# A change to a kernel

A Trainium2 kernel in Tile for eight cores. Each change is traced through the code before it is run; then its result is given, and at the end why.

## The reference

~~~python
import numpy as np
import jax
import jax.numpy as jnp
def _softmax(x, axis=-1):
    return jax.nn.softmax(x, axis=axis)
def _gelu(x):
    return jax.nn.gelu(x, approximate=True)
def _silu(x):
    return jax.nn.silu(x)
def _sigmoid(x):
    return jax.nn.sigmoid(x)
def _layernorm(x, axis=-1, eps=1e-05):
    m = jnp.mean(x, axis=axis, keepdims=True)
    v = jnp.var(x, axis=axis, keepdims=True)
    return (x - m) / jnp.sqrt(v + eps)
def _scatter_add(tgt, idx, src, axis=0):
    return tgt.at[idx].add(src)
def _segment_sum(src, seg, n):
    return jax.ops.segment_sum(src, seg, n)
kernel_name = 'mk_metaformer_d1_conv_nchw256_r4_142b62'
def setup_float32(seed: int=0):
    np.random.seed(seed)
    _w = jnp.asarray
    def _rec_inputs():
        import jax
        import jax.numpy as jnp
        _gk = jax.random.key(0)
        x = -0.0003929 + 0.9999 * jax.random.normal(jax.random.fold_in(_gk, 1), (16, 64, 32, 32), jnp.float32)
        return x
    x = _rec_inputs()
    def _L0_conv_setup():
        import jax, jax.numpy as jnp
        import numpy as np
        from jax import lax
        DN = ('NCHW', 'OHWI', 'NCHW')
        key = jax.random.key(0)
        k1, k2 = jax.random.split(key)
        N, C_IN, H, W, C_OUT, K = (16, 64, 32, 32, 64, 3)
        x = jax.random.normal(k1, (N, C_IN, H, W), dtype=jnp.float32)
        stdv = 1.0 / np.sqrt(C_IN * K * K)
        weight = jax.random.uniform(k2, (C_OUT, K, K, C_IN), dtype=jnp.float32, minval=-stdv, maxval=stdv)
        return {'x': x, 'weight': weight}
    _L0_conv_all = _L0_conv_setup()
    _L0_conv_in = {k: v for k, v in _L0_conv_all.items() if k in ('weight',)}
    del _L0_conv_all
    def _L0_ffn_setup():
        import math
        import jax, jax.numpy as jnp
        import numpy as np
        CAPACITY_FACTOR = 1.25
        TOP_K = 2
        LN_EPS = 1e-05
        def _layer_norm(x, gamma, beta):
            mu = jnp.mean(x, axis=-1, keepdims=True)
            var = jnp.var(x, axis=-1, keepdims=True)
            return (x - mu) * jax.lax.rsqrt(var + LN_EPS) * gamma + beta
        key = jax.random.key(0)
        ks = jax.random.split(key, 4)
        B, S, D, F, E = (8, 1024, 64, 128, 8)
        x = jax.random.normal(ks[0], (B, S, D), dtype=jnp.float32)
        Wr = jax.random.normal(ks[1], (D, E), dtype=jnp.float32) / np.sqrt(D)
        br = jnp.zeros((E,), jnp.float32)
        W1 = jax.random.normal(ks[2], (E, D, F), dtype=jnp.float32) / np.sqrt(D)
        b1 = jnp.zeros((E, F), jnp.float32)
        W2 = jax.random.normal(ks[3], (E, F, D), dtype=jnp.float32) / np.sqrt(F)
        b2 = jnp.zeros((E, D), jnp.float32)
        gamma = jnp.ones((D,), jnp.float32)
        beta = jnp.zeros((D,), jnp.float32)
        return {'x': x, 'Wr': Wr, 'br': br, 'W1': W1, 'b1': b1, 'W2': W2, 'b2': b2, 'gamma': gamma, 'beta': beta}
    _L0_ffn_all = _L0_ffn_setup()
    _L0_ffn_in = {k: v for k, v in _L0_ffn_all.items() if k in ('Wr', 'br', 'W1', 'b1', 'W2', 'b2', 'gamma', 'beta')}
    del _L0_ffn_all
    return {'x': x, 'L0_conv_weight': _L0_conv_in['weight'], 'L0_ffn_Wr': _L0_ffn_in['Wr'], 'L0_ffn_br': _L0_ffn_in['br'], 'L0_ffn_W1': _L0_ffn_in['W1'], 'L0_ffn_b1': _L0_ffn_in['b1'], 'L0_ffn_W2': _L0_ffn_in['W2'], 'L0_ffn_b2': _L0_ffn_in['b2'], 'L0_ffn_gamma': _L0_ffn_in['gamma'], 'L0_ffn_beta': _L0_ffn_in['beta']}
def reference_float32(x, L0_conv_weight, L0_ffn_Wr, L0_ffn_br, L0_ffn_W1, L0_ffn_b1, L0_ffn_W2, L0_ffn_b2, L0_ffn_gamma, L0_ffn_beta):
    import jax
    import jax.numpy as jnp
    def _L0_conv_ref(x, weight):
        import jax, jax.numpy as jnp
        import numpy as np
        from jax import lax
        DN = ('NCHW', 'OHWI', 'NCHW')
        xb = jnp.sign(x)
        wb = jnp.sign(weight)
        conv_sum = lax.conv_general_dilated(xb, wb, window_strides=(1, 1), padding=[(1, 1), (1, 1)], dimension_numbers=DN)
        xpad = jnp.pad(xb, ((0, 0), (0, 0), (0, 0), (1, 1)))
        xprod = xpad[..., :-2] * xpad[..., 1:-1] * xpad[..., 2:]
        wprod = jnp.prod(wb, axis=2)[:, :, None, :]
        conv_prod = lax.conv_general_dilated(xprod, wprod, window_strides=(1, 1), padding=[(1, 1), (0, 0)], dimension_numbers=DN)
        return 0.5 * (conv_sum - conv_prod)
    def _L0_ffn_ref(x, Wr, br, W1, b1, W2, b2, gamma, beta):
        import math
        import jax, jax.numpy as jnp
        import numpy as np
        CAPACITY_FACTOR = 1.25
        TOP_K = 2
        LN_EPS = 1e-05
        def _layer_norm(x, gamma, beta):
            mu = jnp.mean(x, axis=-1, keepdims=True)
            var = jnp.var(x, axis=-1, keepdims=True)
            return (x - mu) * jax.lax.rsqrt(var + LN_EPS) * gamma + beta
        B, S, D = x.shape
        E = Wr.shape[1]
        N = B * S
        K = TOP_K
        logits = jnp.mean(x, axis=1) @ Wr + br
        routing_weights = jax.nn.softmax(logits, axis=-1)
        capacity = float(math.ceil(N * CAPACITY_FACTOR / E))
        expected_loads = routing_weights.sum(axis=0) * (N / B)
        scale = jnp.where(expected_loads > capacity, capacity / expected_loads, 1.0)
        routing_weights = jax.nn.softmax(routing_weights * scale, axis=-1)
        rw_tok = jnp.broadcast_to(routing_weights[:, None, :], (B, S, E)).reshape(N, E)
        top_w, top_i = jax.lax.top_k(rw_tok, K)
        top_w = jax.nn.softmax(top_w, axis=-1)
        xf = x.reshape(N, D)
        h = jax.nn.gelu(jnp.einsum('nd,edf->enf', xf, W1) + b1[:, None, :], approximate=False)
        y = jnp.einsum('enf,efd->end', h, W2) + b2[:, None, :]
        w_dense = jnp.zeros((N, E), x.dtype).at[jnp.arange(N)[:, None], top_i].add(top_w)
        out = jnp.einsum('ne,end->nd', w_dense, y).reshape(B, S, D)
        out = _layer_norm(out + x, gamma, beta)
        return out
    def _gn(v, G=32, eps=1e-05):
        B_, C_, H_, W_ = v.shape
        g = v.reshape(B_, G, C_ // G, H_, W_)
        m = jnp.mean(g, axis=(2, 3, 4), keepdims=True)
        s = jnp.var(g, axis=(2, 3, 4), keepdims=True)
        return ((g - m) / jnp.sqrt(s + eps)).reshape(v.shape)
    def _ln_c(v, eps=1e-06):
        m = jnp.mean(v, axis=1, keepdims=True)
        s = jnp.var(v, axis=1, keepdims=True)
        return (v - m) / jnp.sqrt(s + eps)
    def _ln_t(v, eps=1e-05):
        m = jnp.mean(v, axis=-1, keepdims=True)
        s = jnp.var(v, axis=-1, keepdims=True)
        return (v - m) / jnp.sqrt(s + eps)
    def _to_tokens(v):
        B_, C_, H_, W_ = v.shape
        return v.reshape(B_, C_, H_ * W_).transpose(0, 2, 1)
    def _from_tokens(t, like):
        B_, C_, H_, W_ = like.shape
        return t.transpose(0, 2, 1).reshape(B_, C_, H_, W_)
    x = x + _L0_conv_ref(_ln_c(x), L0_conv_weight)
    t = _to_tokens(x)
    t = t + _L0_ffn_ref(_ln_t(t), L0_ffn_Wr, L0_ffn_br, L0_ffn_W1, L0_ffn_b1, L0_ffn_W2, L0_ffn_b2, L0_ffn_gamma, L0_ffn_beta)
    x = _from_tokens(t, x)
    return x
_drawn_inputs = setup_float32
def setup_float32(seed=0):
    import zlib
    import numpy as np
    out = dict(_drawn_inputs(seed))
    spreads = {'L0_ffn_br': (0.0, 0.1),
     'L0_ffn_b1': (0.0, 0.8),
     'L0_ffn_b2': (0.0, 0.8),
     'L0_ffn_gamma': (1.0, 0.6),
     'L0_ffn_beta': (0.0, 0.8)}
    factors = {'L0_ffn_Wr': 8.0}
    for name, (base, spread) in spreads.items():
        noise = np.random.default_rng([zlib.crc32(name.encode()), seed]).standard_normal(out[name].shape)
        drawn = base * np.exp(spread * noise) if base else spread * noise
        out[name] = jnp.asarray(drawn.astype(out[name].dtype))
    for name, factor in factors.items():
        out[name] = (out[name] * factor).astype(out[name].dtype)
    return out
def setup_inputs():
    return {k: jnp.asarray(v).astype(jnp.bfloat16) for k, v in setup_float32(0).items()}
def reference(**inputs):
    out = reference_float32(**{k: v.astype(jnp.float32) for k, v in inputs.items()})
    return jax.tree.map(lambda v: v.astype(jnp.bfloat16), out)
~~~

## The kernel

This version passes the check below.

~~~python
import concourse.bass as bass
import concourse.tile as tile
from concourse import mybir
from concourse.libnrt import PhysicalAddress, get_dma_mask_from_physical, logical_to_physical_core_id
F32 = mybir.dt.float32
BF = mybir.dt.bfloat16
I32 = mybir.dt.int32
U32 = mybir.dt.uint32
ACT = mybir.ActivationFunctionType
ALU = mybir.AluOpType
AX = mybir.AxisListType
ET = mybir.EngineType
GROUPS = [list(range(8))]
WARM = (19, 2, 3, 3, 4)
PIECES = [(0, 0, 256), (0, 256, 256), (1, 0, 256), (1, 256, 256)]
def input_shard_spec():
    return {"x": (("core_a", "core_b", "hbm"), None, None, None)}
def kernel(tc, ins, outs):
    nc = tc.nc
    out = outs[0]
    V, S, P, G = nc.vector, nc.scalar, nc.tensor, nc.gpsimd
    x_d = ins["x"][:, :, :, :].rearrange("n c h w -> (n c) (h w)")
    with tc.sbuf_pool(name="sb", bufs=1) as sb, tc.psum_pool(name="ps", bufs=1) as ps, tc.manual_schedule():
        uid = [0]
        def T(shape, dt, name):
            return sb.tile(shape, dt, name=name, tag=name)
        def PB(shape, dt, bank):
            uid[0] += 1
            return ps.tile(shape, dt, name=f"ps{uid[0]}", tag=f"ps{uid[0]}", offset=2048 * bank)
        half = lambda h: slice(64 * h, 64 * h + 64)
        xs = T([128, 1024], BF, "xs")
        wraw = T([64, 9, 64], BF, "wraw")
        w1z = [T([128, 8, 128], BF, f"w1z{h}") for h in range(2)]
        wr = T([128, 16], BF, "wr")
        gam = T([128, 1], BF, "gam")
        bet = T([1, 2, 64], BF, "bet")
        w2 = T([128, 8, 64], BF, "w2")
        b1r = T([8, 128], BF, "b1r")
        b2r = T([8, 64], BF, "b2r")
        brb = T([1, 2, 8], BF, "brb")
        rwall = T([8, 16], F32, "rwall")
        NP = len(PIECES)
        every = [T([128, 8, n], BF, f"every{k}") for k, (_, _, n) in enumerate(PIECES)]
        mine = [e[:, 0, :] for e in every]
        X0 = 17 * 32
        nc.scalar.dma_start(out=wraw[:], in_=ins["L0_conv_weight"][:, :, :, :].rearrange("o a b i -> o (a b) i"))
        nc.sync.dma_start(out=xs[:, 0:X0], in_=x_d[:, 0:X0])
        nc.sync.dma_start(out=xs[:, X0:1024], in_=x_d[:, X0:1024])
        S.preload_act_table_set("natural_log_exp_and_others")
        warm = T([128, 512], BF, "warm")
        V.memset(warm[:], 0.0)
        V.memset(wr[:], 0.0)
        for h in range(2):
            nc.sync.dma_start(out=wr[half(h), 8 * h:8 * h + 8], in_=ins["L0_ffn_Wr"][:, :])
        for h in range(2):
            nc.sync.dma_start(out=brb[:, h, :], in_=ins["L0_ffn_br"][:].unsqueeze(0))
        nc.sync.dma_start(out=w2[:], in_=ins["L0_ffn_W2"][:, :, :].rearrange("e f d -> f e d"))
        nc.sync.dma_start(out=b2r[:], in_=ins["L0_ffn_b2"][:, :])
        nc.sync.dma_start(out=b1r[:], in_=ins["L0_ffn_b1"][:, :])
        for h in range(2):
            nc.sync.dma_start(out=bet[:, h, :], in_=ins["L0_ffn_beta"][:].unsqueeze(0))
        for h in range(2):
            nc.sync.dma_start(out=w1z[h][half(h)], in_=ins["L0_ffn_W1"][:, :, :].rearrange("e d f -> d e f"))
        for h in range(2):
            nc.sync.dma_start(out=gam[half(h), :], in_=ins["L0_ffn_gamma"][:].unsqueeze(1))
        with tc.collective(replica_groups=GROUPS, shared_outs=[rwall[:], *[e[:] for e in every]], sems=1 + NP) as cc:
            ident = T([128, 128], BF, "ident")
            G.memset(ident[:], 0.0)
            G.affine_select(out=ident[:], in_=ident[:], compare_op=ALU.not_equal, fill=1.0, base=0,
                            pattern=[[-1, 128]], channel_multiplier=1)
            cneg = T([128, 128], BF, "cneg")
            V.memset(cneg[:], 0.0)
            for h in range(2):
                V.memset(cneg[half(h), half(h)], -1.0 / 64)
            bones = T([128, 2], BF, "bones")
            V.memset(bones[:], 0.0)
            for h in range(2):
                V.memset(bones[half(h), h:h + 1], 1.0 / 64)
            onesb = T([1, 512], BF, "onesb")
            V.memset(onesb[:], 1.0)
            onesf = T([1, 128], F32, "onesf")
            V.memset(onesf[:], 1.0)
            eps8 = T([1, 8], F32, "eps8")
            V.memset(eps8[:], 1e-5)
            capf = T([8, 128], F32, "capf")
            V.memset(capf[:], 1024.0 / 2560.0)
            cm = T([128, 128], BF, "cm")
            V.tensor_tensor(cm[:], cneg[:], ident[:], ALU.add)
            ci = T([64, 2, 2, 64], BF, "ci")
            for k in range(2):
                V.tensor_scalar(ci[:, k, 0], cm[:64, :64], 0.5 - k, None, ALU.mult)
                V.tensor_scalar(ci[:, k, 1], ident[:64, :64], 0.5 - k, None, ALU.mult)
            xb = T([128, 34, 34], BF, "xb")
            xp = T([128, 34, 32], BF, "xp")
            G.memset(xb[:, 0, :], 0.0)
            G.memset(xb[:, 33, :], 0.0)
            G.memset(xb[:, 1:33, 0:1], 0.0)
            G.memset(xb[:, 1:33, 33:34], 0.0)
            G.memset(xp[:, 0, :], 0.0)
            G.memset(xp[:, 33, :], 0.0)
            id38 = T([128, 128], BF, "id38")
            G.tensor_scalar(id38[:], ident[:], 0.375, None, ALU.mult)
            G.tensor_scalar(wr[:], wr[:], 1.0 / 1024, None, ALU.mult)
            for h in range(2):
                G.memset(w1z[h][half(1 - h)], 0.0)
            b2d = T([8, 2, 64], BF, "b2d")
            for h in range(2):
                G.tensor_copy(b2d[:, h, :], b2r[:])
            w2a = T([128, 8, 32], F32, "w2a")
            G.tensor_tensor(w2a[:], w2[:, :, 0:32], w2[:, :, 32:64], ALU.add)
            n = 16
            while n:
                G.tensor_tensor(w2a[:, :, 0:n], w2a[:, :, 0:n], w2a[:, :, n:2 * n], ALU.add)
                n //= 2
            w2m = T([128, 8], F32, "w2m")
            G.tensor_scalar(w2m[:], w2a[:, :, 0], 1.0 / 64, None, ALU.mult)
            w2c = T([128, 8, 64], BF, "w2c")
            G.tensor_tensor(w2c[:], w2[:], w2m[:].unsqueeze(2).broadcast_to([128, 8, 64]), ALU.subtract)
            gamf = T([128, 1], F32, "gamf")
            G.tensor_copy(gamf[:], gam[:])
            wm_ps = PB([128, 512], F32, 7)
            def busy(n, dst, cols=128):
                for _ in range(n):
                    P.matmul(dst[:, 0:cols], warm[:, 0:128], warm[:, 0:cols], start=True, stop=True)
            busy(WARM[0], wm_ps)
            sg = T([64, 12, 64], BF, "sg")
            gp = T([64, 9, 64], BF, "gp")
            sgv = sg[:, 0:9].rearrange("o (a b) i -> o a b i", a=3)
            p1 = T([128, 32, 32], BF, "p1")
            c_ps = [PB([128, 16, 32], F32, 4 + k) for k in range(2)]
            cv = [c[:].rearrange("p a b -> p (a b)") for c in c_ps]
            P.matmul(cv[0], cm[:], xs[:, 0:512], start=True, stop=True)
            P.matmul(cv[1][:, 0:32], cm[:], xs[:, 512:X0], start=True, stop=True)
            busy(WARM[1], wm_ps)
            P.matmul(cv[1][:, 32:512], cm[:], xs[:, X0:1024], start=True, stop=True)
            busy(WARM[2], wm_ps)
            S.activation(sg[:, 0:3], wraw[:, 0:3], ACT.Sign)
            V.tensor_scalar(gp[:, 3:9], wraw[:, 3:9], 0.0, None, ALU.is_gt)
            V.scalar_tensor_tensor(sg[:, 3:9], wraw[:, 3:9], 0.0, gp[:, 3:9], ALU.is_lt, ALU.subtract)
            S.activation(xb[:, 1:17, 1:33], c_ps[0][:], ACT.Sign)
            S.activation(xb[:, 17:18, 1:33], c_ps[1][:, 0:1, :], ACT.Sign)
            V.tensor_tensor(sg[:, 9:12], sgv[:, :, 0], sgv[:, :, 1], ALU.mult)
            V.tensor_tensor(sg[:, 9:12], sg[:, 9:12], sgv[:, :, 2], ALU.mult)
            wtc_ps = PB([128, 12, 64], F32, 0)
            wtr_ps = [PB([128, n, 64], F32, b) for n, b in ((8, 2), (4, 3))]
            wtc = T([128, 12, 64], BF, "wtc")
            wtr = T([128, 12, 64], BF, "wtr")
            def wtrans(dst, which, t):
                for f in range(2):
                    P.matmul(dst[half(f)], sg[:, t], ci[:, 1 if 3 <= t <= 9 else 0, which], start=True, stop=True)
            for t in range(12):
                wtrans(wtc_ps[:, t], 0, t)
            busy(WARM[3], wm_ps)
            V.tensor_copy(wtc[:, 0:4], wtc_ps[:, 0:4])
            S.activation(wtc[:, 4:8], wtc_ps[:, 4:8], ACT.Copy)
            S.activation(wtc[:, 8:12], wtc_ps[:, 8:12], ACT.Copy)
            S.activation(xb[:, 18:33, 1:33], c_ps[1][:, 1:16, :], ACT.Sign)
            for a, b in ((0, 17), (17, 32)):
                V.tensor_tensor(p1[:, a:b, :], xb[:, a + 1:b + 1, 0:32], xb[:, a + 1:b + 1, 2:34], ALU.mult)
                V.tensor_tensor(xp[:, a + 1:b + 1, :], p1[:, a:b, :], xb[:, a + 1:b + 1, 1:33], ALU.mult)
            def raw_weights():
                for t in range(12):
                    wtrans(wtr_ps[0][:, t] if t < 8 else wtr_ps[1][:, t - 8], 1, t)
                V.tensor_copy(wtr[:, 0:8], wtr_ps[0][:])
                S.activation(wtr[:, 8:12], wtr_ps[1][:], ACT.Copy)
            def conv(dst, w, center, q, taps):
                for t in taps:
                    for h in range(2):
                        for f in range(2):
                            r0 = 16 * q + 8 * f
                            if t == 0:
                                lhsT = center[half(h), half(h)]
                                rhs = xs[half(h), r0 * 32:r0 * 32 + 256].rearrange("p (a b) -> p a b", b=32)
                            elif t < 10:
                                kh, kw = divmod(t - 1, 3)
                                lhsT = w[half(h), t - 1, :]
                                rhs = xb[half(h), r0 + kh:r0 + kh + 8, kw:kw + 32]
                            else:
                                lhsT = w[half(h), t - 1, :]
                                rhs = xp[half(h), r0 + t - 10:r0 + t - 2, :]
                            P.matmul(dst[h][half(f)], lhsT, rhs, start=(t == 0 and w is wtc), stop=(t == 12), skip_group_check=True)
            c2_ps = [[PB([128, 8, 32], F32, (6 if q == 0 else 4) + h) for h in range(2)] for q in range(2)]
            x2_ps = [PB([128, 2, 8, 32], F32, h) for h in range(2)]
            x2v = [[x2_ps[h][:, q] for h in range(2)] for q in range(2)]
            sm = PB([128, 512], F32, 3)
            v2_ps = [sm[:, 8 * q:8 * q + 8] for q in range(2)]
            g_ps = [PB([128, 64], F32, 6)[:] for q in range(2)]
            lgt = PB([128, 24], F32, 7)
            lg_ps = lgt[:, 0:16]
            ld_ps = lgt[:, 16:24]
            b_ps = PB([128, 24], F32, 2)[:]
            c2b = T([128, 2, 512], BF, "c2b")
            sq2 = T([128, 2, 512], BF, "sq2")
            lv = T([128, 2, 8], F32, "lv")
            rr2 = T([128, 2, 8], BF, "rr2")
            gb = T([128, 2, 8, 8], BF, "gb")
            xt = T([128, 2, 512], BF, "xt")
            def variance(dst, blocks):
                P.matmul(dst[:, 0:2 * len(blocks)], onesf[:], eps8[:, 0:2 * len(blocks)], start=True, stop=False, skip_group_check=True)
                for j, b in enumerate(blocks):
                    P.matmul(dst[:, 2 * j:2 * j + 2], b, bones[:], start=False, stop=True, skip_group_check=True)
            def evac(q):
                src = [c2_ps[q][h][:].rearrange("p a b -> p (a b)") for h in range(2)]
                cs = slice(q * 256, q * 256 + 256)
                S.activation(sq2[:, 0, cs], src[0], ACT.Square)
                V.tensor_copy(c2b[:, 1, cs], src[1])
                V.tensor_copy(c2b[:, 0, cs], src[0])
                S.activation(sq2[:, 1, cs], src[1], ACT.Square)
            def stats(q):
                at = [(h, q * 256 + b * 128) for h in range(2) for b in range(2)]
                variance(v2_ps[q], [sq2[:, h, c:c + 128] for h, c in at])
                S.activation(lv[:, q], v2_ps[q], ACT.Ln)
                S.activation(rr2[:, q], lv[:, q], ACT.Exp, scale=-0.5)
                for j, (h, c) in enumerate(at):
                    P.matmul(g_ps[q][:, 16 * j:16 * j + 16], c2b[:, h, c:c + 128], wr[:], start=True, stop=True, skip_group_check=True)
                V.tensor_copy(gb[:, q].rearrange("p a b -> p (a b)"), g_ps[q])
            def logits(q):
                if q == 0:
                    P.matmul(lg_ps, onesb[:, 0:128], brb[:].rearrange("p a b -> p (a b)"), start=True, stop=False, skip_group_check=True)
                for j in range(8):
                    h = j // 4
                    P.matmul(lg_ps[:, 8 * h:8 * h + 8], rr2[:, q, j:j + 1].broadcast_to([128, 128]), gb[:, q, j, :],
                             start=False, stop=(q == 1 and j == 7), skip_group_check=True)
            b1T = T([128, 8], F32, "b1T")
            b2T = T([128, 8], BF, "b2T")
            b2c = T([128, 8], F32, "b2c")
            conv(c2_ps[0], wtc, cm, 0, range(13))
            raw_weights()
            evac(0)
            conv(c2_ps[1], wtc, cm, 1, range(8))
            P.matmul(b_ps[:, 0:8], b1r[:], ident[:8, :8], start=True, stop=True, skip_group_check=True)
            P.matmul(b_ps[:, 8:16], b2d[:].rearrange("e h d -> e (h d)"), ident[:8, :8], start=True, stop=True, skip_group_check=True)
            stats(0)
            S.activation(b1T[:], b_ps[:, 0:8], ACT.Copy)
            S.activation(b2T[:], b_ps[:, 8:16], ACT.Copy)
            conv(c2_ps[1], wtc, cm, 1, range(8, 13))
            evac(1)
            logits(0)
            P.matmul(b_ps[:, 16:24], cm[:], b2T[:], start=True, stop=True, skip_group_check=True)
            S.activation(b2c[:], b_ps[:, 16:24], ACT.Copy)
            for h in range(2):
                P.matmul(x2_ps[h][:].rearrange("p q a b -> p (q a b)"), bet[:].rearrange("a b c -> a (b c)"), onesb[:],
                         start=True, stop=False, skip_group_check=True)
            conv(x2v[0], wtr, ident, 0, range(2))
            stats(1)
            conv(x2v[0], wtr, ident, 0, range(2, 5))
            logits(1)
            m1 = T([128, 2], F32, "m1")
            V.tensor_reduce(m1[:], lg_ps.rearrange("p (a b) -> p a b", a=2), AX.X, ALU.max, negate=True)
            ee = T([128, 2, 8], F32, "ee")
            ss = T([128, 2], F32, "ss")
            for h in range(2):
                S.activation(ee[:, h], lg_ps[:, 8 * h:8 * h + 8], ACT.Exp, bias=m1[:, h:h + 1], accum_out=ss[:, h:h + 1])
            rs = T([128, 2], F32, "rs")
            V.reciprocal(rs[:], ss[:])
            rw = T([128, 2, 8], F32, "rw")
            V.tensor_tensor(rw[:], ee[:], rs[:].unsqueeze(2).broadcast_to([128, 2, 8]), ALU.mult)
            inc = cc.remote_dma_broadcast_einops(rwall[:], rw[0:1].rearrange("p a b -> p (a b)"), remote_sem=cc.sems[0],
                                                 repeat="R p f -> S (R p) f")
            def bcast(dst, r, cols, idn):
                for b, js in enumerate(cols):
                    for f in range(2):
                        P.matmul(dst[half(f), b * 128:(b + 1) * 128], r[:, js + f:js + f + 1].broadcast_to([128, 64]), idn[:],
                                 start=True, stop=True)
            rr2f = rr2[:].rearrange("p a b -> p (a b)")
            rb_ps = [PB([128, 512], F32, b) for b in (2, 6)]
            for h in range(2):
                bcast(rb_ps[h][:], rr2f, [4 * h, 4 * h + 2, 8 + 4 * h, 8 + 4 * h + 2], ident)
                V.tensor_tensor(xt[:, h], c2b[:, h], rb_ps[h][:], ALU.mult)
            conv(x2v[0], wtr, ident, 0, range(5, 13))
            conv(x2v[1], wtr, ident, 1, range(6))
            S.preload_act_table(ACT.Gelu)
            cc.wait_inc(cc.sems[0], inc, acquire=[rwall[:]])
            for h in range(2):
                P.matmul(ld_ps, capf[:], rwall[:, 8 * h:8 * h + 8], start=(h == 0), stop=(h == 1), skip_group_check=True)
            conv(x2v[1], wtr, ident, 1, range(6, 13))
            wm_ps = PB([128, 512], F32, 6)
            busy(WARM[4], wm_ps)
            rc = T([128, 8], F32, "rc")
            V.reciprocal(rc[:], ld_ps)
            z = T([128, 2, 8], F32, "z")
            V.scalar_tensor_tensor(z[:], rc[:].unsqueeze(1).broadcast_to([128, 2, 8]), 1.0, rw[:], ALU.min, ALU.mult)
            m8 = T([128, 2, 8], F32, "m8")
            ix = T([128, 2, 8], U32, "ix")
            regs = {}
            for h in range(2):
                V.max(m8[:, h], z[:, h])
            for h in range(2):
                V.max_index(ix[:, h], m8[:, h], z[:, h])
            d8 = T([128, 2, 8], F32, "d8")
            V.tensor_tensor(d8[:], m8[:], m8[:, :, 0:1].broadcast_to([128, 2, 8]), ALU.subtract)
            t8 = T([128, 2, 8], F32, "t8")
            S.activation(t8[:], d8[:], ACT.Tanh, scale=0.5)
            def load_regs(h, engine):
                _, vals = nc.values_load_multi_w_load_instructions(
                    ix[0:1, h, 0:2], engines={engine}, min_val=0, max_val=7,
                    skip_runtime_bounds_check_because="max_index over 8 values gives 0..7")
                regs[engine, h] = vals
            load_regs(0, ET.DVE)
            load_regs(1, ET.Pool)
            nt = T([128, 2, 8], F32, "nt")
            rn = T([128, 2, 8], F32, "rn")
            e8 = T([128, 2, 8], F32, "e8")
            s8 = T([128, 2], F32, "s8")
            q8 = T([128, 2], F32, "q8")
            dp = T([128, 2], F32, "dp")
            th = T([128, 2], F32, "th")
            tw = T([128, 2, 2], F32, "tw")
            w2s = T([128, 2, 2, 64], BF, "w2s")
            b2s = T([128, 2], F32, "b2s")
            b2t = T([128, 2], F32, "b2t")
            b2u = T([128, 2], F32, "b2u")
            hb = [[T([128, 2, n], BF, f"hb{k}_{s}") for s in range(2)] for k, (_, _, n) in enumerate(PIECES)]
            sq3 = [T([128, n], BF, f"sqc{k}") for k, (_, _, n) in enumerate(PIECES)]
            u = [T([128, n], BF, f"u{k}") for k, (_, _, n) in enumerate(PIECES)]
            ny = T([128, NP, 8], F32, "ny")
            na = T([128, NP, 8], F32, "na")
            nw = T([128, NP, 8], F32, "nw")
            r3 = T([128, NP, 8], BF, "r3")
            y_ps = [PB([128, n], F32, (2, 6)[k % 2]) for k, (_, _, n) in enumerate(PIECES)]
            v3 = [PB([128, 8], F32, 3)[:] for k in range(NP)]
            r_ps = [PB([128, n], F32, 7) for k, (_, _, n) in enumerate(PIECES)]
            h_ps = {}
            def mm1(k, s):
                h, c0, n = PIECES[k]
                h_ps[k, s] = PB([128, 2, 256], F32, (4, 5)[s])
                for f in range(2):
                    P.matmul(h_ps[k, s][:, f, 0:n], w1z[f][:, bass.ds(regs[ET.PE, h][s], 1), :].rearrange("p a f -> p (a f)"),
                             xt[:, h, c0:c0 + n], start=True, stop=True)
            def gelu(k, s):
                h, c0, n = PIECES[k]
                S.activation(hb[k][s][:], h_ps[k, s][:, :, 0:n], ACT.Gelu, bias=b1T[:, bass.ds(regs[ET.Activation, h][s], 1)])
            def mm2(k):
                h, c0, n = PIECES[k]
                P.matmul(y_ps[k][:], ident[:], xt[:, h, c0:c0 + n], start=True, stop=False, skip_group_check=True)
                for s in range(2):
                    for f in range(2):
                        P.matmul(y_ps[k][half(f), :], w2s[:, h, s, :], hb[k][s][:, f, :], start=False, stop=(s == 1), skip_group_check=True)
            def square(k):
                h, c0, n = PIECES[k]
                S.activation(sq3[k][:], y_ps[k][:], ACT.Square, bias=b2s[:, h:h + 1])
            def var3(k):
                variance(v3[k], [sq3[k][:, b:b + 128] for b in range(0, PIECES[k][2], 128)])
            def rstd(k):
                w = 2 * (PIECES[k][2] // 128)
                v, y, a, ww = v3[k][:, 0:w], ny[:, k, 0:w], na[:, k, 0:w], nw[:, k, 0:w]
                steps = [
                    lambda: V.tensor_scalar(y.bitcast(I32), v.bitcast(I32), -0.5, float(0x5F3759DF), ALU.mult, ALU.add),
                    lambda: V.tensor_tensor(a, y, y, ALU.mult),
                    lambda: V.tensor_tensor(ww, a, v, ALU.mult),
                    lambda: V.scalar_tensor_tensor(a, ww, -10.0 / 3, ww, ALU.add, ALU.mult),
                    lambda: V.scalar_tensor_tensor(r3[:, k, 0:w], a, 5.0, y, ALU.add, ALU.mult),
                ]
                def run(n):
                    for _ in range(n):
                        steps.pop(0)()
                return run
            def bc3(k):
                bcast(r_ps[k][:], r3[:, k], list(range(0, 2 * (PIECES[k][2] // 128), 2)), id38)
            def evac3(k):
                h, c0, n = PIECES[k]
                if k == NP - 1:
                    S.activation(u[k][:], y_ps[k][:], ACT.Identity, bias=b2g[:, h:h + 1], scale=gamf[:])
                else:
                    V.tensor_scalar(u[k][:], y_ps[k][:], b2s[:, h:h + 1], gamf[:], ALU.add, ALU.mult)
            def scale3(k):
                V.tensor_tensor(u[k][:], u[k][:], r_ps[k][:], ALU.mult)
            def add3(k):
                h, c0, n = PIECES[k]
                x2 = x2_ps[h][:].rearrange("p q a b -> p (q a b)")[:, c0:c0 + n]
                V.tensor_tensor(mine[k], u[k][:], x2, ALU.add)
            b2g = T([128, 2], F32, "b2g")
            def weights(h):
                E, et = (V, ET.DVE) if h == 0 else (G, ET.Pool)
                for i in range(2):
                    E.tensor_scalar(w2s[:, h, i, :], w2c[:, bass.ds(regs[et, h][i], 1), :].rearrange("p a d -> p (a d)"),
                                    tw[:, h, i:i + 1], None, ALU.mult)
                for i, dst in enumerate((b2t, b2u)):
                    E.tensor_tensor(dst[:, h:h + 1], b2c[:, bass.ds(regs[et, h][i], 1)], tw[:, h, i:i + 1], ALU.mult)
                E.tensor_tensor(b2s[:, h:h + 1], b2t[:, h:h + 1], b2u[:, h:h + 1], ALU.add)
                E.tensor_tensor(b2g[:, h:h + 1], b2s[:, h:h + 1], gamf[:], ALU.mult)
            V.tensor_scalar(nt[:], t8[:], -1.0, 1.0, ALU.mult, ALU.add)
            V.reciprocal(rn[:], nt[:])
            V.scalar_tensor_tensor(e8[:], t8[:], 1.0, rn[:], ALU.add, ALU.mult)
            V.tensor_reduce(s8[:], e8[:], AX.X, ALU.add)
            V.reciprocal(q8[:], s8[:])
            V.scalar_tensor_tensor(dp[:], e8[:, :, 1], -1.0, q8[:], ALU.add, ALU.mult)
            r = [rstd(k) for k in range(NP)]
            load_regs(0, ET.PE)
            load_regs(0, ET.Activation)
            mm1(0, 0)
            gelu(0, 0)
            S.activation(th[:], dp[:], ACT.Tanh, scale=0.5)
            mm1(0, 1)
            gelu(0, 1)
            V.tensor_scalar(tw[:, :, 0], th[:], -0.5, 0.5, ALU.mult, ALU.add)
            V.tensor_scalar(tw[:, :, 1], th[:], 0.5, 0.5, ALU.mult, ALU.add)
            load_regs(1, ET.PE)
            load_regs(1, ET.Activation)
            weights(0)
            weights(1)
            mm1(1, 0)
            gelu(1, 0)
            mm2(0)
            mm1(1, 1)
            square(0)
            gelu(1, 1)
            mm1(2, 0)
            gelu(2, 0)
            evac3(0)
            var3(0)
            r[0](5)
            mm1(2, 1)
            mm2(1)
            square(1)
            evac3(1)
            gelu(2, 1)
            mm1(3, 0)
            gelu(3, 0)
            bc3(0)
            mm1(3, 1)
            var3(1)
            r[1](1)
            scale3(0)
            r[1](1)
            add3(0)
            r[1](3)
            mm2(2)
            square(2)
            evac3(2)
            gelu(3, 1)
            bc3(1)
            var3(2)
            r[2](1)
            scale3(1)
            r[2](1)
            add3(1)
            r[2](3)
            mm2(3)
            square(3)
            evac3(3)
            var3(3)
            bc3(2)
            r[3](1)
            scale3(2)
            r[3](1)
            add3(2)
            r[3](3)
            bc3(3)
            scale3(3)
            add3(3)
            od = out[:, :, :, :].rearrange("(r n) c (q f h) w -> n q f c r (h w)", r=8, q=2, f=2)
            for arm in tc.SwitchCoreId([ET.Pool, ET.SP], n=512):
                rank = arm.logical % 8
                root = logical_to_physical_core_id(arm.logical - rank, arm.node_id_4, trn_type="TRN2")
                pa = PhysicalAddress.from_phys(root)
                me = arm.pa.phys
                if rank:
                    for k in range(NP):
                        cc.remote_dma(every[k][:, rank, :], mine[k], remote_sem=cc.sems[1 + k], pid=pa.pnc, routing_id=pa.rid,
                                      dma_engine_mask=get_dma_mask_from_physical(me, root))
                else:
                    srcs = [logical_to_physical_core_id(arm.logical + j, arm.node_id_4, trn_type="TRN2") for j in range(1, 8)]
                    inc = sum(bin(get_dma_mask_from_physical(q, me)).count("1") for q in srcs)
                    for k, (h, c0, n) in enumerate(PIECES):
                        cc.wait_inc(cc.sems[1 + k], inc, acquire=[every[k][:]])
                        for f in range(2):
                            nc.sync.dma_start(out=od[h, c0 // 256, f, :, :, 0:n], in_=every[k][half(f)])
~~~

## The check

Each version is built for the chip and then run in the instruction-level simulator with its race detector on. The run must end, and the outputs must be finite and agree with the reference within bounds. A version can fail by a data race, a semaphore race, a deadlock, NaN or inf, wrong values, a read of memory that it has not written, or a refusal by the build. The simulator fills memory that was never written with NaN and refuses most reads of bytes that still belong to an earlier tile. Tile gives a tile its slot at its first write; tiles of one tag take their slots in the order in which the code first writes them, while other ready work may be reordered; a deadlock over slots is found when the kernel is built. The race detector takes semaphore waits and drains, with what follows from them, as order. Queue order serves between TensorE's matmuls and transposes, except in the row-tile case below; on another engine it does not order a compute instruction's write after an earlier compute instruction's read, whatever the distance. It also counts as data races, when nothing orders them, two engines on one PSUM bank and 32-partition quadrant, reads included; two matmuls from different row tiles of one tiling mode into one bank and quadrant; and two Pool instructions in which different Q7 cores both read or both write the same 16 partitions, the cores being counted from each operand's start partition. A wait on an engine's compute instruction covers its earlier compute instructions. Most reads of SBUF or PSUM bytes last written under another tensor's name are refused, padding included.

## Change 1, to the kernel above

~~~diff
--- before.py
+++ after.py
@@ -11,7 +11,7 @@
 AX = mybir.AxisListType
 ET = mybir.EngineType
 GROUPS = [list(range(8))]
-WARM = (19, 2, 3, 3, 4)
+WARM = (19, 2, 3, 3)
 PIECES = [(0, 0, 256), (0, 256, 256), (1, 0, 256), (1, 256, 256)]
 def input_shard_spec():
     return {"x": (("core_a", "core_b", "hbm"), None, None, None)}
@@ -178,7 +178,7 @@
                             else:
                                 lhsT = w[half(h), t - 1, :]
                                 rhs = xp[half(h), r0 + t - 10:r0 + t - 2, :]
-                            P.matmul(dst[h][half(f)], lhsT, rhs, start=(t == 0 and w is wtc), stop=(t == 12), skip_group_check=True)
+                            P.matmul(dst[h][half(f)], lhsT, rhs, start=(t == 0), stop=(t == 12), skip_group_check=True)
             c2_ps = [[PB([128, 8, 32], F32, (6 if q == 0 else 4) + h) for h in range(2)] for q in range(2)]
             x2_ps = [PB([128, 2, 8, 32], F32, h) for h in range(2)]
             x2v = [[x2_ps[h][:, q] for h in range(2)] for q in range(2)]
@@ -238,12 +238,9 @@
             logits(0)
             P.matmul(b_ps[:, 16:24], cm[:], b2T[:], start=True, stop=True, skip_group_check=True)
             S.activation(b2c[:], b_ps[:, 16:24], ACT.Copy)
-            for h in range(2):
-                P.matmul(x2_ps[h][:].rearrange("p q a b -> p (q a b)"), bet[:].rearrange("a b c -> a (b c)"), onesb[:],
-                         start=True, stop=False, skip_group_check=True)
-            conv(x2v[0], wtr, ident, 0, range(2))
+            conv(x2v[0], wtr, ident, 0, range(4))
             stats(1)
-            conv(x2v[0], wtr, ident, 0, range(2, 5))
+            conv(x2v[0], wtr, ident, 0, range(4, 7))
             logits(1)
             m1 = T([128, 2], F32, "m1")
             V.tensor_reduce(m1[:], lg_ps.rearrange("p (a b) -> p a b", a=2), AX.X, ALU.max, negate=True)
@@ -267,15 +264,13 @@
             for h in range(2):
                 bcast(rb_ps[h][:], rr2f, [4 * h, 4 * h + 2, 8 + 4 * h, 8 + 4 * h + 2], ident)
                 V.tensor_tensor(xt[:, h], c2b[:, h], rb_ps[h][:], ALU.mult)
-            conv(x2v[0], wtr, ident, 0, range(5, 13))
-            conv(x2v[1], wtr, ident, 1, range(6))
+            conv(x2v[0], wtr, ident, 0, range(7, 13))
+            conv(x2v[1], wtr, ident, 1, range(2))
             S.preload_act_table(ACT.Gelu)
             cc.wait_inc(cc.sems[0], inc, acquire=[rwall[:]])
             for h in range(2):
                 P.matmul(ld_ps, capf[:], rwall[:, 8 * h:8 * h + 8], start=(h == 0), stop=(h == 1), skip_group_check=True)
-            conv(x2v[1], wtr, ident, 1, range(6, 13))
-            wm_ps = PB([128, 512], F32, 6)
-            busy(WARM[4], wm_ps)
+            conv(x2v[1], wtr, ident, 1, range(2, 9))
             rc = T([128, 8], F32, "rc")
             V.reciprocal(rc[:], ld_ps)
             z = T([128, 2, 8], F32, "z")
@@ -317,13 +312,13 @@
             na = T([128, NP, 8], F32, "na")
             nw = T([128, NP, 8], F32, "nw")
             r3 = T([128, NP, 8], BF, "r3")
-            y_ps = [PB([128, n], F32, (2, 6)[k % 2]) for k, (_, _, n) in enumerate(PIECES)]
+            y_ps = [PB([128, n], F32, 2) for k, (_, _, n) in enumerate(PIECES)]
             v3 = [PB([128, 8], F32, 3)[:] for k in range(NP)]
             r_ps = [PB([128, n], F32, 7) for k, (_, _, n) in enumerate(PIECES)]
             h_ps = {}
             def mm1(k, s):
                 h, c0, n = PIECES[k]
-                h_ps[k, s] = PB([128, 2, 256], F32, (4, 5)[s])
+                h_ps[k, s] = PB([128, 2, 256], F32, (4, 5, 6)[(2 * k + s) % 3])
                 for f in range(2):
                     P.matmul(h_ps[k, s][:, f, 0:n], w1z[f][:, bass.ds(regs[ET.PE, h][s], 1), :].rearrange("p a f -> p (a f)"),
                              xt[:, h, c0:c0 + n], start=True, stop=True)
@@ -401,16 +396,20 @@
             weights(1)
             mm1(1, 0)
             gelu(1, 0)
+            conv(x2v[1], wtr, ident, 1, range(9, 13))
+            mm1(1, 1)
             mm2(0)
-            mm1(1, 1)
             square(0)
             gelu(1, 1)
             mm1(2, 0)
             gelu(2, 0)
+            mm1(2, 1)
+            for h in range(2):
+                P.matmul(x2_ps[h][:].rearrange("p q a b -> p (q a b)"), bet[:].rearrange("a b c -> a (b c)"), onesb[:],
+                         start=False, stop=True, skip_group_check=True)
             evac3(0)
             var3(0)
             r[0](5)
-            mm1(2, 1)
             mm2(1)
             square(1)
             evac3(1)
~~~

### Trace

1. The hunks in order.
 - `WARM` loses its fifth entry.
 - `conv` sets `start=(t == 0)` for every weight set. The condition `w is wtc` is gone, so the PSUM banks 0 and 1 of `x2_ps` are affected.
 - The two `bet` matmuls that opened `x2_ps` are removed. `conv(x2v[0], ...)` is re-cut into 0..3, 4..6 and 7..12.
 - `conv(x2v[1], ...)` is re-cut into 0..1, 2..8 and 9..12. The bank 6 `wm_ps` filler of `WARM[4]` is removed.
 - Every `y_ps` moves to bank 2, and `h_ps` rotates over banks 4, 5 and 6.
 - `conv(x2v[1], 9..12)` and `mm1(1, 1)` go before `mm2(0)`, and `mm1(2, 1)` goes earlier. The `bet` matmuls return with `start=False, stop=True`, after every conv tap.

2. `WARM = (19, 2, 3, 3)`: the remaining uses are `WARM[0]` to `WARM[3]`, and the only `WARM[4]` line is deleted. The deleted `wm_ps` was written and never read, so no wait depended on its contents. The earlier `wm_ps` in bank 7 stays and serves `busy(WARM[3], wm_ps)`. This closes.

3. Tap coverage. For q=0: `range(4)`, `range(4, 7)` and `range(7, 13)` give 0..12 once each. For q=1: `range(2)`, `range(2, 9)` and `range(9, 13)` give 0..12 once each. The operands `wtr`, `xb`, `xp` and `xs` are all written before the first of these. No tap is lost or doubled.

4. Rotation of `h_ps`, by `(2 * k + s) % 3`: (0,0) bank 4, (0,1) bank 5, (1,0) bank 6, (1,1) bank 4, (2,0) bank 5, (2,1) bank 6, (3,0) bank 4, (3,1) bank 5. Can a PE write wait for a read that the code places later?
 - `mm1(1,1)` needs `gelu(0,0)`, which is earlier. `mm1(2,0)` needs `gelu(0,1)`, earlier.
 - `mm1(2,1)` needs `gelu(1,0)`, earlier. `mm1(3,0)` needs `gelu(1,1)`, earlier.
 - `mm1(3,1)` needs `gelu(2,0)`, earlier.
 - Bank 6 was last held by `rb_ps[1]`, read by the `xt[:, 1]` multiply long before `mm1(1,0)`.
 - Banks 4 and 5 were last held by `c2_ps[1]`, read in `evac(1)`.
 Each tile is 2 x 256 x 4 = 2048 bytes, exactly one bank. No cycle appears.

5. `y_ps` in bank 2 alone. `mm2(0)` follows the `rb_ps[0]` read by `xt[:, 0]`. `mm2(1)` comes after `square(0)` and `evac3(0)`; `mm2(2)` after `square(1)` and `evac3(1)`; `mm2(3)` after `square(2)` and `evac3(2)`. Every earlier reader is already in program order, so the tile dependencies order the banks without a deadlock. `y_ps` no longer touches bank 6, so it does not meet `h_ps` there.

6. The register moves: `mm1(1,1)` uses `regs[ET.PE, 0]`, loaded by `load_regs(0, ET.PE)` before `mm1(0,0)`. `mm1(2,1)` uses `regs[ET.PE, 1]`, loaded before `weights(0)`. `mm2(0)` needs `w2s[:, 0]` from `weights(0)` and `hb[0]` from `gelu(0,0)` and `gelu(0,1)`, all earlier. This closes.

7. Now the accumulation in `x2_ps`. `x2_ps[h]` is `[128, 2, 8, 32]` F32, so 512 fp32 columns, one whole bank: bank 0 for h=0, bank 1 for h=1. `x2v[0][h]` covers columns 0..255 and `x2v[1][h]` covers columns 256..511 of the same bank. The question is what the second `start=True` does to the first half.
 The Trainium skill's page on PSUM states that a `first_mm` matmul clears the written-bits, not the data, over the whole 2 KiB bank on the quadrants it writes, and then sets them only on the columns it writes.

8. Bits by hand for bank 0 (h=0), partitions 0..63 (f=0).
 - q=0, t=0, `start=True`: the bits of columns 0..511 are cleared; columns 0..255 are overwritten with x and their bits set.
 - q=0, t=1..12, `start=False`: the bits of columns 0..255 are set, so each tap adds. After t=12 they hold x plus the conv result, all before q=1 begins. That much is right.
 - q=1, t=0, `start=True`: the bits of columns 0..511 are cleared again; columns 256..511 are overwritten with x and set. Columns 0..255 keep their data, but their bits are now clear.
 - q=1, t=1..12: columns 256..511 accumulate. Columns 0..255 are not addressed, so their bits stay clear.
 The f=1 matmuls do the same on partitions 64..127, and h=1 does the same in bank 1.

9. The late matmul is `P.matmul(x2_ps[h][:].rearrange("p q a b -> p (q a b)"), bet..., onesb[:], start=False, stop=True, ...)`, M=128 and N=512. In columns 256..511 the bits are set, so beta is added. In columns 0..255 the bits are clear, so the same page's rule makes it overwrite: these columns become beta alone, and x plus conv is lost. Does another write to columns 0..255 set the bits between? `x2_ps` is written only by `conv` and this matmul, and no other tile is placed in bank 0 or 1 after `wtc_ps`. None does.

10. The consumer is `add3(k)`: `x2 = x2_ps[h][...][:, c0:c0 + n]`, then `V.tensor_tensor(mine[k], u[k][:], x2, ALU.add)`. Pieces 0 and 2 have c0 = 0, so they read exactly the overwritten columns 0..255. Half of all output pixels then lack the residual input and the conv term, whose sizes are of order one or more. The values are finite, because beta and `u` are finite. Pieces 1 and 3 (c0 = 256) remain right.

11. Could an earlier failure come from ordering around the late `bet` matmul? It follows all conv taps on the PE queue. It contracts over one row, K=1 with M=128, whereas conv uses K=64, M=64 tiles, and `mm1(1,1)`, `mm2(0)`, `mm1(2,0)` and `mm1(2,1)` lie between. So two row tiles of one tiling mode do not meet there. Within `conv`, h=0 and h=1 write different banks. `add3(0)`, the first reader of bank 0, comes later and waits by the tile dependency. No race is found.

12. Checks: `skip_group_check=True` stands on every conv and `bet` matmul, so a group reopened in one bank is not refused on the printed lines. `bet` is BF `[1, 128]` and `onesb` is BF `[1, 512]`, as legal after the move as the operands require. Semaphores and the remote transfers are untouched.

13. Weighing: the bank rotation, order and registers close. The one fault is certain on every schedule, since the second `start=True` always clears the bits of the first half before the `start=False` beta write. The forecast is finite output with columns 0..255 of each image replaced by beta plus the FFN term, outside the bounds.

Verdict before the run: it gives wrong values (chance of passing: 4 in 100).

### Result

The version gave wrong values.

~~~text
AssertionError: relative error 6.575680e-01 > 2e-2
assert 0.657567954049399 < 0.02
~~~

## Trying a fix

Steps 8 to 10 found it: the second `start=True` leaves columns 0..255 of each `x2_ps` bank to be overwritten by beta, giving relative error 6.575680e-01 against 2e-2. Only q=0 may start a `wtr` group; q=1 finds its bits clear. The `wtc` groups have their own banks.

~~~diff
--- before.py
+++ after.py
@@ -179,5 +179,5 @@
                                 lhsT = w[half(h), t - 1, :]
                                 rhs = xp[half(h), r0 + t - 10:r0 + t - 2, :]
-                            P.matmul(dst[h][half(f)], lhsT, rhs, start=(t == 0), stop=(t == 12), skip_group_check=True)
+                            P.matmul(dst[h][half(f)], lhsT, rhs, start=(t == 0 and (w is wtc or q == 0)), stop=(t == 12), skip_group_check=True)
             c2_ps = [[PB([128, 8, 32], F32, (6 if q == 0 else 4) + h) for h in range(2)] for q in range(2)]
             x2_ps = [PB([128, 2, 8, 32], F32, h) for h in range(2)]
~~~

With q=0, t=0 each half `f` clears its quadrants over the whole bank, so q=1, t=0 overwrites columns 256..511 and later taps add there. The bits of columns 0..255 stay set, so beta adds in all 512 columns. The risk is that q=1 opens on bytes last written by `wtc_ps` without a start flag; clear bits make that an overwrite. No order, bank or tile changes, though the wrong values could have hidden another fault. Chance of passing: 90 in 100.

The patched version passed the check.

The pass bears out the cause and the forecast: the simulator took the q=1 start without a flag as an overwrite. The try's remark that q=1 opens on bytes last written by `wtc_ps` holds for bank 0 only. `wtc_ps` ends at byte 3072, so columns 256..511 of bank 1 had not been written at all; there an add would have met the simulator's NaN fill. The patched version was not run on a chip. The patch cures the fault, adds no order and gives up only the flag on the q=1 start. Another place to mend is ahead of the taps: zero both `x2_ps` banks with a VectorE memset and set no start flag there.

## Why change 1 failed

The deciding rule is on the Trainium skill's PSUM page: a first matmul clears the written-bits, not the data, over the whole bank on the quadrants it writes. Before the change, `bet` opened all 512 columns and `t == 0 and w is wtc` kept any `wtr` tap from starting again. The page measured this rule on trn2, so a chip would also lose those sums, without an error; not run.

The trace in hindsight. The forecast before the first run was right, and steps 8 and 9 decided it. The remark of step 9 that no other tile is placed in bank 0 or 1 after `wtc_ps` also holds: `wtc_ps` occupies 12 x 64 x 4 = 3072 bytes, in banks 0 and 1, and after it only `x2_ps` is placed there. The reopened group was not refused, as step 12 expected, and no race or deadlock was reported first, as steps 4, 5 and 11 expected. The new bank rotation, the `y_ps` move, the re-cut taps and the late full-bank `bet` matmul all stand in the patched version, which passed.

To carry over. When a matmul that opened a whole PSUM bank is moved behind groups that each start in part of that bank, follow the written-bits column by column: a later start on the same quadrants clears the bits of the finished half, and a following non-start matmul over it overwrites.
